# A change to a kernel

A Trainium2 kernel in raw Bass. Each change is traced through the code before it is run; then its result is given, and at the end why.

## The inputs

The reference program's inputs, by name, type and shape:

~~~text
x: float32 [4, 512, 128]
ctx_1024: float32 [4, 32, 128]
mask_SxS2_bk0: bool [512, 32]
g_xattn: float32 [2]
g_ffn: float32 [2]
L0_xattn_Wq: float32 [128, 128]
L0_xattn_Wkv: float32 [128, 256]
L0_ffn_Wr: float32 [8, 128]
L0_ffn_Wqkv: float32 [8, 128, 384]
L0_ffn_Wo: float32 [8, 128, 128]
L1_xattn_Wq: float32 [128, 128]
L1_xattn_Wk: float32 [128, 128]
L1_xattn_Wv: float32 [128, 128]
L1_xattn_Wo: float32 [128, 128]
L1_ffn_ln_gamma: float32 [128]
L1_ffn_ln_beta: float32 [128]
L1_ffn_router_w: float32 [8, 128]
L1_ffn_gate_up_w: float32 [8, 768, 128]
L1_ffn_down_w: float32 [8, 128, 384]
L1_ffn_shared_gate_up_w: float32 [256, 128]
L1_ffn_shared_down_w: float32 [128, 128]
~~~

## The kernel

This version passes the check below. Parts that the changes do not touch are left out, as marked.

~~~python
from contextlib import ExitStack
import numpy as np
import concourse.bass as bass
from concourse import mybir
F32 = mybir.dt.float32
F16 = mybir.dt.float16
BF16 = mybir.dt.bfloat16
I32 = mybir.dt.int32
U32 = mybir.dt.uint32
ALU = mybir.AluOpType
ACT = mybir.ActivationFunctionType
AX = mybir.AxisListType
ds = bass.ds
P = 128
B, S, D = 4, 512, 128
T = S // P
NT = B * T
KC = 32
E = 8
J = S // E
H = 16
HD = D // H
HC = P // KC
NC = H // HC
NROT = 64
FF = 384
FC = FF // P
NF = 2 * FC
WS = 256.0
TP = 2 * P
DT = TP // P
NS = NT - DT
REG = NS * P + TP
TILES = (2 * NS * P + E * (TP - 1)) // TP
LISTED = TILES - E
ROUNDS = -(-LISTED // 8)
TTAB = 8 * ROUNDS
PAY_W = D + 3
LN_EPS = 1e-5
TOPV = -3.0e38
NQ = 2 * D + D + 1
W_QK = 0
W_GU = W_QK + E * 2 * D
W_DN = W_GU + E * 2 * FF
W_SG = W_DN + E * FC * D
W_SD = W_SG + 2 * D
W_END = W_SD + D
CH = 512
CHUNKS = -(-W_END // CH)
GROUPS = ((0, 4), (4, 8), (8, 12), (12, NS), (NS, NT))
SPARSE = len(GROUPS) - 1
GROUP_OF_LAST = {hi - 1: g for g, (lo, hi) in enumerate(GROUPS)}
TURN_BANK = ((6, 7), (6, 7), (6, 7), (0, 1), (4, 5))
DENSE_FIRST = 3
WEIGHTED = (2, 0, 1)
DOWN_IN_6 = (1, 3)
STEPS = [("shared", b) for b in range(B)] + [("dense", e) for e in range(DENSE_FIRST)] + [("rows", n) for n in range(TILES)] + [("dense", e) for e in range(DENSE_FIRST, E)]
STEP_OF = {n: s for s, (kind, n) in enumerate(STEPS) if kind == "rows"}
LAST_ROWS = STEP_OF[TILES - 1]
DIAGONALS = [(t, c) for t in range(3 * T) for c in range(2)]
DIAGONAL_AT = {STEP_OF[1] + i: DIAGONALS[i:i + 1] for i in range(16)}
DIAGONAL_AT.update({STEP_OF[17] + i: DIAGONALS[16 + 2 * i:18 + 2 * i] for i in range(4)})
GATE_BANK = {0: 2, 1: 0, 2: 4}
EARLY = 12
AT_ONCE = 3
LOW_FIRST = 7
WLOAD = 4
WRING = 3 * WLOAD
NX = E * B // 2
TAB_BANK = (2, 6, 5, 7)
A_EVERY = 3
A_PE = {"xt": 6, "scores": 8, "et": 10, "mix": 12, "xt2": 21, "logits": 22}
A_ACT = {"norm": 2, "xt_out": 3, "exp": 6, "et_out": 7, "norm2": 15, "xt2_out": 18, "high": 61}
A_DVE = {"stats": -23, "shift": 13, "sum": 13, "add": 18}
A_POOL = {"rstd": -44, "rstd2": 11, "low": 28}
X_EVERY = 3
X_PE = {"project": 0, "turn": 6, "scores": 6.5, "et": 11, "mix": 14}
X_ACT = {"rows": 2, "turn_out": 4.5, "exp": 6, "et_out": 10.5, "high": 15}
X_DVE = {"rotate": 0, "max": 6, "scale": 7, "low": 16}
C_EVERY = 1
C_PE = {"first_key": -5.25, "scatter": -5.2, "keys": -5.1, "xt": 0.5, "scores": 1.6, "et": 3, "pv": 4, "ot": 5.5, "w": 6, "turn": 9.1,
        "logits": 10.5, "rank": 11.4}
C_ACT = {"early_chunk": -4.9, "keys_out": -4.8, "last_key_out": -1.95, "first_norm": -1.9, "chunk": -1.15, "norm": 1.1, "xt_out": 1.8, "exp": 3.2, "e1t": 4.5, "ont": 6.5, "norm2": 8,
         "high": 8.6, "turn_out": 10.8}
C_DVE = {"residual": -4.8, "shift": 1.9, "over_sum": 4.4, "add": 6.3, "affine": 7.6, "low": 8.9,
         "route": 10.9, "slots": 12}
C_POOL = {"rstd": -4.6, "early_low": -5.3, "low": -0.9, "rstd2": 6.5, "send": 12.5, "send2": 16.1}
C_FIRST = 3
C_PE_AT = {("turn", 11): 19.95, ("logits", 11): 20.6, ("turn", 13): 21.2, ("logits", 13): 21.4, ("rank", 11): 21.5,
           ("turn", 15): 22.2, ("logits", 15): 22.5, ("rank", 13): 22.6}
C_ACT_AT = {("turn_out", 11): 20.55, ("norm2", 13): 20.7, ("high", 13): 20.9, ("turn_out", 13): 21.6,
            ("norm2", 15): 21.9, ("high", 15): 22.1, ("turn_out", 15): 22.3}
C_DVE_AT = {("affine", 13): 20.8, ("low", 13): 21.0, ("route", 11): 21.4, ("slots", 11): 21.6,
            ("affine", 15): 22.0, ("low", 15): 22.1, ("route", 13): 22.2,
            ("route", 15): 22.5, ("slots", 13): 22.9}
C_POOL_AT = {("rstd2", 13): 19.4, ("rstd2", 15): 21.5, ("send2", 7): 21.6, ("send", 11): 21.7, ("send2", 11): 21.8, ("send", 13): 21.9}
FILL_LOAD, FILL_NORM, FILL_CROSS, FILL_SELECT, FILL_ROUND = 10, 4, 2, 3, 4
C_ID, C_HM, C_HR, C_S, C_STP, C_EREG, C_I8, C_P8, C_2T = 0, 128, 144, 160, 208, 256, 264, 272, 280
C_END = C_2T + NT
G_ID, G_IOTA, G_TRIG, G_COMB, G_TRI, G_ONE = 0, 128, 192, 704, 832, 960
G_END = 1088
def skewed(n, every, at, moved={}):
    return [(stage, i) for _, i, stage in sorted((moved.get((stage, i), every * i + slot), i, stage)
                                                 for stage, slot in at.items() for i in range(n))]
def build(nc, x_in, ctx_in, mask_in, gx_in, gf_in, wq0_in, wkv0_in, wr0_in, wv0_in, wo0_in, wk1_in,
          wq1_in, wv1_in, wo1_in, gamma_in, beta_in, router_in, wbig_in, c32_in, c16_in, cbf_in,
          pad_in, out):
    disp = nc.dram_tensor("dispatched_rows", ((E + 1) * REG, PAY_W), F32).ap()
    ytok = nc.dram_tensor("expert_rows", (2 * B * S, D), F32).ap()
# ... lines 110 to 112 left out
    with ExitStack() as ctx:
        def sb(name, shape, dt=F32):
            return ctx.enter_context(nc.sbuf_tensor(name, shape, dt))
        def sem(name):
            return ctx.enter_context(nc.semaphore(name))
        psum = ctx.enter_context(nc.psum_tensor("bank", [P, 8 * 512], F32))
        bank = [psum[:, i * 512:(i + 1) * 512] for i in range(8)]
# ... lines 120 to 169 left out
        tab = region_t[:, 0:E * 2 * D].rearrange("p (e h d) -> p e h d", e=E, h=2)
        pay = region_t[:, :].rearrange("p (n w) -> p n w", w=PAY_W)
        es = sb("cross_sub", [P, B, T, KC])
        nm = sb("neg_max", [P, B, T])
# ... lines 174 to 212 left out
        on = xf[:, 2 * P:4 * P].rearrange("p (r n) -> p r n", r=2)
# ... lines 214 to 219 left out
        rsum = sb("r_sum", [P, NT])
        ptop = sb("r_ptop", [P, NT, 2])
        ntg = sb("minus_tanh_gate", [P, 1])
        rtop = sb("r_top", [P, NT, 8])
        ridx = sb("r_idx", [P, T, 8], U32)
        gdif = sb("top2_difference_of", [P, NT])
        gone = sb("second_share", [P, NT])
        gate = sb("gates", [P, NT, 2])
        efd = sb("dense_expert_of", [P, DT, 2])
        ohd = sb("dense_one_hot", [P, DT, 2, E])
        dgate = sb("dense_gates", [P, DT, 2])
        comb = sb("dense_share", [P, DT, E])
        ef = sb("expert_of", [P, T, 2])
        oh = sb("one_hot", [P, T, 2, E])
        msel = sb("routed", [P, NT, E], F16)
        rk = sb("rank_row", [P, T, E])
        ohr = sb("one_hot_row", [P, T, 2, E])
        slotf = sb("slot_f", [P, T, 2])
        slot = sb("slot", [P, NT, 2], I32)
        tsum = sb("tile_sum", [P, E])
        base = sb("routed_before", [P, B + 1, E], F16)
        cnt = sb("count", [P, E])
        cnti = sb("count_i", [P, E], I32)
        ntil = sb("tiles_of", [P, E])
        ncum = sb("tiles_upto", [P, E])
        ge, gn = (wf[:, (8 + i) * CH:(8 + i) * CH + TTAB * E].rearrange("p (s e) -> p s e", e=E) for i in range(2))
        te = sb("tile_expert", [P, TTAB])
        tb = sb("tiles_before", [P, TTAB])
        trow = sb("tile_row", [P, TTAB])
        trow_i = sb("tile_row_i", [P, TTAB], I32)
        tw = sb("tile_window", [P, ROUNDS, 8])
        tpack = sb("tile_pack", [P, ROUNDS])
        te_i = sb("tile_pack_i", [P, ROUNDS], I32)
        onee = sb("ones_e", [P, E])
        padt = sb("pad_rows", [P, PAY_W])
        HB = 2 * FF
        xd = wf[:, 0:8 * PAY_W].rearrange("p (r h w) -> p r h w", r=4, h=2)
        dst = sb("slot_dest", [P, TILES, 2], I32)
        xdt = wf[:, 8 * PAY_W:8 * PAY_W + 2 * TP].bitcast(F16).rearrange("p (r n) -> p r n", r=2)
        sil = region_w[:, 0:2 * HB].rearrange("p (r n) -> p r n", r=2)
        diag = [xh[:, :, :], region_s[:, :].bitcast(F32).rearrange("p (t d) -> p t d", d=D)]
        hid = xf[:, 0:2 * HB].rearrange("p (r n) -> p r n", r=2)
        hsplit = region_k[:, 0:3, :].rearrange("p a b -> p (a b)").bitcast(F16).rearrange("p (r n) -> p r n", r=2)
        xt_ps = bank[6][:, 0:TP].bitcast(F16)
        yv = [region_k[:, 3, r * TP:(r + 1) * TP] for r in range(2)] + [xf[:, 2 * HB + r * TP:2 * HB + (r + 1) * TP] for r in range(2)]
        x_loaded = [sem(f"x_loaded{b}") for b in range(B)]
        ctx_loaded = sem("ctx_loaded")
# ... lines 267 to 356 left out
        cross1_mixed = sem("cross1_mixed")
        cross1_over_sum = sem("cross1_over_sum")
        cross1_turned = sem("cross1_turned")
        cross1_turned_out = sem("cross1_turned_out")
        cross1_projected = sem("cross1_projected")
        cross1_added = sem("cross1_added")
        ffn_stats = sem("ffn_stats")
        ffn_normed = sem("ffn_normed")
        ffn_rstd = sem("ffn_rstd")
        ffn_affine = sem("ffn_affine")
        ffn_high = sem("ffn_high")
        ffn_low = sem("ffn_low")
        ffn_turned = sem("ffn_turned")
        ffn_turned_out = sem("ffn_turned_out")
        route_logits = sem("route_logits")
        logits_read = sem("logits_read")
        route_exp = sem("route_exp")
        top2_difference = sem("top2_difference")
        top2_tanh = sem("top2_tanh")
        routed_marked = sem("routed_marked")
        route_ranks = sem("route_ranks")
        slots_ready = sem("slots_ready")
        sent = sem("sent")
        router_split = sem("router_split")
        counts_made = sem("counts_made")
        tiles = sem("tiles")
        padded = sem("padded")
        rows_loaded = [sem(f"rows_loaded{r}") for r in range(4)]
        dest_ready = sem("dest_ready")
        rows_turned = sem("rows_turned")
        rows_turned_out = sem("rows_turned_out")
        gate_made = sem("gate_made")
        up_made = sem("up_made")
        silu_done = sem("silu_done")
        hidden_done = sem("hidden_done")
        hidden_high = sem("hidden_high")
        hidden_low = sem("hidden_low")
        down_made = sem("down_made")
        rows_ready = sem("rows_ready")
        rows_sent = [sem(f"rows_sent{r}") for r in range(4)]
        sum_done = sem("sum_done")
        gates_done = sem("gates_done")
        gate_diagonals = sem("gate_diagonals")
        rows_weighted = sem("rows_weighted")
        def columns(s):
            return S if STEPS[s][0] == "shared" else HB
        def gate_up_bank(s):
            return GATE_BANK.get(s, 3 * ((s + 1) % 2))
        def gate_ps(s):
            c = gate_up_bank(s) * 512
            return psum[:, c:c + columns(s)]
        def up_ps(s):
            c = gate_up_bank(s) * 512 + columns(s)
            return psum[:, c:c + columns(s)]
        SUM_BANK = 3 - gate_up_bank(len(STEPS) - 1)
        def down_bank(s):
            return bank[6] if s in DOWN_IN_6 else bank[7]
        def wait(eng, s, v):
            if not isinstance(v, int) or v > 0:
                eng.wait_ge(s, v)
        block = ctx.enter_context(nc.Block())
        @block.sync
        def _(eng):
# ... lines 420 to 430 left out
            eng.dma_start(c16[:, :], c16_in).then_inc(c16_loaded, 16)
            eng.dma_start(cbf[:, :], cbf_in).then_inc(c16_loaded, 16)
            eng.dma_start(wk1[:, :], wk1_in).then_inc(layer1_loaded, 16)
            eng.dma_start(wq1[:, :], wq1_in).then_inc(layer1_loaded, 16)
            eng.dma_start(wv1[:, :], wv1_in).then_inc(layer1_loaded, 16)
            eng.dma_start(wo1[:, :], wo1_in).then_inc(layer1_loaded, 16)
            eng.dma_start(gamma[:, :], gamma_in.rearrange("(a n) -> a n", a=1).partition_broadcast(P)).then_inc(layer1_loaded, 16)
            eng.dma_start(beta[:, :], beta_in.rearrange("(a n) -> a n", a=1).partition_broadcast(P)).then_inc(layer1_loaded, 16)
            eng.dma_start(router[:, :], router_in).then_inc(layer1_loaded, 16)
            eng.dma_start(mask8[:, :, :], mask_in).then_inc(layer1_loaded, 16)
            for i in range(len(w_loaded)):
                lo, hi = i * WLOAD * CH, min((i + 1) * WLOAD * CH, W_END)
                at = lo % (WRING * CH)
                if i >= WRING // WLOAD:
                    eng.wait_ge(w_low_done, (i + 1) * WLOAD - WRING)
                eng.dma_start(wf[:, at:at + hi - lo], wbig_in[:, lo:hi]).then_inc(w_loaded[i], 16)
            eng.dma_start(padt[:, :], pad_in).then_inc(padded, 16)
            eng.wait_ge(padded, 16)
            for e in range(E + 1):
                n = (REG if e < E else TP) // P
                eng.dma_start(disp[e * REG:e * REG + n * P, :].rearrange("(n p) w -> p n w", p=P),
                              padt[:, :].rearrange("p (n w) -> p n w", n=1).to_broadcast((P, n, PAY_W))).then_inc(padded, 16)
            eng.wait_ge(w_low_done, CHUNKS)
            eng.wait_ge(sent, 16 * 2 * NS)
            for n in range(TILES):
                wait(eng, rows_turned, n - 3)
                wait(eng, dest_ready, n - 3)
                if n == E:
                    eng.wait_ge(tiles, 2)
                row = n * REG if n < E else eng.value_load(trow_i[0:1, n - E:n - E + 1], min_val=0, max_val=E * REG)
                eng.dma_start(xd[:, n % 4, :, :], disp[ds(row, TP), :].rearrange("(h p) w -> p h w", p=P)).then_inc(rows_loaded[n % 4], 16)
            for r in range(4):
                eng.wait_ge(rows_sent[r], 32 * len(range(r, TILES, 4)))
            for g in (2, 3, 0, 1):
                n = slice(*GROUPS[g])
                eng.dma_start(yk[:, n, :], ytok_v[:, n, :]).then_inc(x_loaded[g], 16)
            for g, ready, count in ((2, sum_done, 1), (3, sum_done, 2), (SPARSE, rows_ready, len(STEPS)), (0, sum_done, 3),
                                    (1, sum_done, 4)):
                n = slice(*GROUPS[g])
                eng.wait_ge(ready, count)
                eng.dma_start(out_v[:, n, :], x[:, n, :]).then_inc(stored, 16)
            eng.wait_ge(stored, 16 * len(GROUPS))
        @block.scalar
        def _(act):
            act.dma_start(c32[:, :], c32_in).then_inc(c32_loaded, 16)
            nc.scalar.preload_act_table(ACT.Exp)
            act.wait_ge(k0_made, 1)
            act.activation(k0t[:, :], bank[7][:, 0:B * KC], ACT.Copy).then_inc(k0_out, 1)
            def normalise(b, ready, done, tiles=None):
                act.wait_ge(ready, b + 1)
                for t in tiles or range(b * T, (b + 1) * T):
                    last = act.activation(xh[:, t, :], x[:, t, :], ACT.Identity, bias=nmr[:, t:t + 1],
                                          scale=rstd[:, t:t + 1])
                last.then_inc(done, 1)
            def split_high(i):
                if i % WLOAD == 0:
                    act.wait_ge(w_loaded[i // WLOAD], 16)
                n = min(CH, W_END - i * CH)
                r = slice(i % WRING * CH, i % WRING * CH + n)
                act.activation(wf[:, r], wf[:, r], ACT.Copy, scale=WS).then_inc(a_link, 1)
                act.wait_ge(a_link, i + 1)
                act.activation(wh[:, i * CH:i * CH + n], wf[:, r], ACT.Copy).then_inc(w_high_done, 1)
# ... lines 493 to 578 left out
            for stage, t in skewed(NT, C_EVERY, C_ACT, C_ACT_AT):
                b, g = t // T, GROUP_OF_LAST.get(t)
                lo, hi = GROUPS[g] if g is not None else (0, 0)
                if stage == ("early_chunk" if t < C_FIRST else "chunk") and EARLY + t < CHUNKS:
                    split_high(EARLY + t)
                elif stage == "keys_out" and t < B - 1 or stage == "last_key_out" and t == 0:
                    c = t if stage == "keys_out" else B - 1
                    act.wait_ge(wqk1_made, c + 1)
                    act.activation(a1[:, c, :], bank[2 + c][:, :], ACT.Copy).then_inc(wqk1_out, 1)
# ... lines 588 to 609 left out
                elif stage == "high" and g is not None:
                    act.wait_ge(ffn_affine, g + 1)
                    act.activation(pay[:, lo:hi, 0:D // 2].bitcast(F16), xh[:, lo:hi, :], ACT.Copy).then_inc(ffn_high, 1)
                elif stage == "turn_out" and g is not None:
                    for h in range(2):
                        act.wait_ge(ffn_turned, 2 * g + h + 1)
                        act.activation(ntt[:, h, lo * P:hi * P], bank[TURN_BANK[g][h]][:, 0:(hi - lo) * P],
                                       ACT.Copy).then_inc(ffn_turned_out, 1)
            act.wait_ge(logits_read, len(GROUPS))
            act.activation(prob[:, :, :], prob[:, :, :], ACT.Exp, scale=1.0 / WS)
            act.activation(ptop[:, :, :], ptop[:, :, :], ACT.Exp, scale=1.0 / WS).then_inc(route_exp, 1)
            nc.scalar.preload_act_table(ACT.Silu)
            def rows_out_of(s):
                act.wait_ge(rows_turned, STEPS[s][1] + 1)
                wait(act, up_made, s - 1)
                act.activation(xdt[:, s % 2, :], xt_ps, ACT.Copy).then_inc(rows_turned_out, 1)
            for s in range(-2, len(STEPS)):
                v = s % 2
                ahead = STEPS[s + 2] if s + 2 < len(STEPS) else ("", 0)
                late = ahead[1] < 2
                if ahead[0] == "rows" and not late:
# ... lines 631 to 646 left out
                for t, c in DIAGONAL_AT.get(s, ()):
                    if (t, c) == (0, 0):
                        act.wait_ge(gates_done, 1)
                        act.wait_ge(ffn_low, len(GROUPS))
                    act.activation(diag[c][:, t, :], ident, ACT.Copy, scale=gate[:, t, c:c + 1]).then_inc(gate_diagonals, 1)
        @block.gpsimd
        def _(pool):
            links = [0]
            def link(ins):
                links[0] += 1
                ins.then_inc(g_link, 1)
                pool.wait_ge(g_link, links[0])
            def bcp(ap, n):
                p, a = ap.shape
                return ap.rearrange("p (a o) -> p a o", o=1).to_broadcast((p, a, n))
            pool.memset(wr0[:, E:KC], 0.0).then_inc(router_padded, 1)
            link(pool.memset(mhalf[:, :], -0.5))
            def rstd_of(b, ready, done, tiles=None):
                n = slice(*(tiles or (b * T, (b + 1) * T)))
                pool.wait_ge(ready, b + 1)
                pool.tensor_scalar(nmr[:, n], mv[:, n, 0], -1.0, 0.0, ALU.mult, ALU.add)
                link(pool.tensor_scalar(ve[:, n], mv[:, n, 1], LN_EPS, 1.0, ALU.add, ALU.mult))
                link(pool.tensor_tensor(rstd[:, n], ve[:, n], mhalf[:, n], ALU.pow))
                pool.tensor_tensor(nmr[:, n], nmr[:, n], rstd[:, n], ALU.mult).then_inc(done, 1)
            def split_low(i):
                pool.wait_ge(w_high_done, i + 1)
                n = min(CH, W_END - i * CH)
                r = slice(i % WRING * CH, i % WRING * CH + n)
                c = slice(i * CH, i * CH + n)
                pool.tensor_tensor(wl[:, c], wf[:, r], wh[:, c], ALU.subtract).then_inc(w_low_done, 1)
# ... lines 677 to 695 left out
            pool.wait_ge(one_hot_made, NT)
            for b in range(B):
                pool.tensor_tensor(vblk[:, b, :, 0:HD], vrep[:, b, :].rearrange("p (h d) -> p h d", d=HD),
                                   bcp(c32[:, C_HR:C_HR + H], HD), ALU.mult)
                pool.tensor_copy(vblk[:, b, :, HD], c32[:, C_HR:C_HR + H]).then_inc(v_blocks_done, 1)
            for n in range(NX):
                q = n % 4
                pool.wait_ge(rope_products, n + 1)
                wait(pool, qk_turned, n - 3)
                pool.tensor_tensor(qk[:, q, :, 0:NROT], rpa[:, q, :, :], rpb[:, q, :, :], ALU.add).then_inc(rope_done, 1)
                if n >= 2 and LOW_FIRST + n - 2 < EARLY:
                    split_low(LOW_FIRST + n - 2)
            pool.wait_ge(gathered, B)
            pool.wait_ge(one_hot_turned, NT)
            pool.wait_ge(k1_out, 1)
            for b in range(B):
                pool.tensor_tensor(kbl[:, b, :].rearrange("p (h k) -> p h k", k=KC),
                                   k1t[:, b, :].rearrange("p (a k) -> p a k", a=1).to_broadcast((P, H, KC)),
                                   bcp(c32[:, C_HM:C_HM + H], KC), ALU.mult).then_inc(k_blocks_done, 1)
            def send_rows(tiles_of_group):
                for t in tiles_of_group:
                    for c in range(2):
                        pool.indirect_dma_start(disp, bass.IndirectOffsetOnAxis(slot[:, t, c:c + 1].bitcast(U32), 0),
                                                pay[:, t, :], None).then_inc(sent, 16)
            for stage, t in skewed(NT, C_EVERY, C_POOL, C_POOL_AT):
                b, g = t // T, GROUP_OF_LAST.get(t)
                lo, hi = GROUPS[g] if g is not None else (0, 0)
                if stage == "rstd" and t % T == 0:
                    rstd_of(b, pre1_stats, pre1_rstd)
                elif stage == ("early_low" if t < C_FIRST else "low") and EARLY + t < CHUNKS:
                    split_low(EARLY + t)
                elif stage == "rstd2" and g is not None:
                    rstd_of(g, ffn_stats, ffn_rstd, (lo, hi))
                elif stage == "send" and g is not None and g < SPARSE:
                    pool.wait_ge(padded, 16 * (E + 2))
                    pool.wait_ge(slots_ready, g + 1)
                    pool.wait_ge(ffn_high, g + 1)
                    pool.wait_ge(ffn_low, g + 1)
                    send_rows(range(lo, lo + 2))
                elif stage == "send2" and g is not None and g < SPARSE:
                    send_rows(range(lo + 2, hi))
            for n in range(TILES):
                pool.wait_ge(dest_ready, n + 1)
                pool.wait_ge(rows_ready, STEP_OF[n] + 1)
                for h in range(2):
                    pool.indirect_dma_start(ytok, bass.IndirectOffsetOnAxis(dst[:, n, h:h + 1].bitcast(U32), 0),
                                            yv[n % 4][:, h * D:(h + 1) * D], None,
                                            bounds_check=2 * B * S - 1, oob_is_err=False).then_inc(rows_sent[n % 4], 16)
        @block.vector
        def _(dve):
            links = [0]
            def link(ins):
                links[0] += 1
                ins.then_inc(v_link, 1)
                dve.wait_ge(v_link, links[0])
            def norm_stats(b, done):
                for t in range(b * T, (b + 1) * T):
                    last = dve.bn_stats(st[:, t, :], x[:, t, :])
                link(last)
                for t in range(b * T, (b + 1) * T):
                    last = dve.bn_aggr(mv[:, t, :], st[:, t, :])
                last.then_inc(done, 1)
            def bc(ap, n):
                p, a = ap.shape
                return ap.rearrange("p (a o) -> p a o", o=1).to_broadcast((p, a, n))
# ... lines 761 to 785 left out
            for r in range(J // 8):
                src = work if r else bank[2][:, :]
                link(dve.max(top8[:, :], src))
                dve.match_replace(work, top8[:, :], src, TOPV).then_inc(top_round, 1)
# ... lines 790 to 819 left out
                    def table(c0, w):
                        return tab[:, e:e + 1, h, c0:c0 + w].to_broadcast((P, 2, w))
# ... lines 822 to 846 left out
            dve.tensor_reduce(anyk[:, :], maskf[:, :, :], AX.X, ALU.max)
            dve.memset(base[:, 0, :], 0.0)
            dve.memset(onee[:, :], 1.0)
            dve.tensor_scalar(ntg[:, :], tg[:, 3:4], -1.0, None, ALU.mult)
            link(dve.tensor_scalar(tgw[:, :], tg[:, 3:4], 1.0 / WS, None, ALU.mult))
            link(dve.tensor_scalar(router16[:, 0, :], router[:, :], WS, None, ALU.mult))
            dve.scalar_tensor_tensor(router16[:, 1, :], router[:, :], WS, router16[:, 0, :], ALU.mult,
                                     ALU.subtract).then_inc(router_split, 1)
            dve.tensor_copy(pay[:, :, D], c32[:, C_2T:C_2T + NT])
            dve.memset(pay[:, :, D + 2], 0.0)
            for stage, t in skewed(NT, C_EVERY, C_DVE, C_DVE_AT):
                b, g = t // T, GROUP_OF_LAST.get(t)
                lo, hi = GROUPS[g] if g is not None else (b * T, (b + 1) * T)
                n, w = slice(lo, hi), hi - lo
                if stage == "residual" and t % T == 0:
# ... lines 862 to 898 left out
                elif stage == "low" and g is not None:
                    dve.wait_ge(ffn_high, g + 1)
                    dve.tensor_tensor(pay[:, n, D // 2:D].bitcast(F16), xh[:, n, :], pay[:, n, 0:D // 2].bitcast(F16),
                                      ALU.subtract).then_inc(ffn_low, 1)
                elif stage == "route" and g is not None:
# ... lines 904 to 907 left out
                    link(last)
                    chosen, hot = (ef, oh) if g < SPARSE else (efd, ohd)
                    for u in range(w):
                        last = dve.max_index(ridx[:, u, :], rtop[:, lo + u, :], l3[:, u, :])
                    if g == SPARSE:
                        dve.tensor_tensor(ptop[:, :, :], rtop[:, :, 0:2], rtop[:, :, 0:1].to_broadcast((P, NT, 2)), ALU.subtract)
                    last = dve.tensor_tensor(prob[:, n, :], l3, rtop[:, n, 0:1].to_broadcast((P, w, E)), ALU.subtract)
                    last.then_inc(logits_read, 1)
                    dve.wait_ge(logits_read, g + 1)
                    link(dve.tensor_copy(chosen[:, 0:w, :], ridx[:, 0:w, 0:2]))
                    if g < SPARSE:
                        dve.tensor_copy(pay[:, n, D + 1], ef[:, 0:w, 1])
                    link(dve.tensor_tensor(hot[:, 0:w, :, :].rearrange("p t c e -> p (t c) e"),
                                           c32[:, C_I8:C_I8 + E].rearrange("p (a e) -> p a e", a=1).to_broadcast((P, 2 * w, E)),
                                           bc(chosen[:, 0:w, :].rearrange("p t c -> p (t c)"), E), ALU.is_equal))
                    if g < SPARSE:
                        link(dve.tensor_tensor(msel[:, n, :], oh[:, 0:w, 0, :], oh[:, 0:w, 1, :], ALU.add))
                        link(dve.tensor_reduce(tsum[:, :], msel[:, n, :].rearrange("p t e -> p e t"), AX.X, ALU.add))
                        dve.tensor_tensor(base[:, g + 1, :], base[:, g, :], tsum[:, :], ALU.add).then_inc(routed_marked, 1)
                elif stage == "slots" and g is not None and g < SPARSE:
                    dve.wait_ge(route_ranks, g + 1)
                    link(dve.tensor_tensor(rk[:, 0:w, :], bank[TURN_BANK[g][1]][:, 0:w * E].rearrange("p (t e) -> p t e", e=E),
                                           c32[:, C_EREG:C_EREG + E].rearrange("p (a e) -> p a e", a=1).to_broadcast((P, w, E)),
                                           ALU.add))
                    for c in range(2):
                        last = dve.tensor_tensor(ohr[:, 0:w, c, :], oh[:, 0:w, c, :], rk[:, 0:w, :], ALU.mult)
                    link(last)
                    link(dve.tensor_reduce(slotf[:, 0:w, :], ohr[:, 0:w, :, :], AX.X, ALU.add))
                    dve.tensor_copy(slot[:, n, :], slotf[:, 0:w, :]).then_inc(slots_ready, 1)
            def over_tiles(v):
                return v.rearrange("p (a e) -> p a e", a=1).to_broadcast((P, TTAB, E))
            def tiles_counted():
                dve.wait_ge(counts_made, 1)
                dve.tensor_copy(cnt[:, :], bank[6][:, 0:E]).then_inc(tiles, 1)
            def tiles_numbered():
                dve.wait_ge(tiles, 1)
                link(dve.tensor_scalar(cnti[:, :], cnt[:, :], -1.0, 0.0, ALU.add, ALU.max))
                link(dve.tensor_scalar(cnti[:, :], cnti[:, :], 8, None, ALU.logical_shift_right))
                link(dve.tensor_copy(ntil[:, :], cnti[:, :]))
                link(dve.tensor_tensor_scan(ncum[:, :], onee[:, :], ntil[:, :], 0.0, ALU.mult, ALU.add))
            def tiles_placed():
                link(dve.tensor_tensor(ge[:, :, :], bc(c32[:, C_S:C_S + TTAB], E), over_tiles(ncum[:, :]), ALU.is_ge))
                link(dve.tensor_reduce(te[:, :], ge[:, :, :], AX.X, ALU.add))
                link(dve.tensor_tensor(gn[:, :, :], ge[:, :, :], over_tiles(ntil[:, :]), ALU.mult))
                link(dve.tensor_reduce(tb[:, :], gn[:, :, :], AX.X, ALU.add))
            def windows_packed():
                link(dve.scalar_tensor_tensor(trow[:, :], tb[:, :], -float(TP), c32[:, C_STP:C_STP + TTAB], ALU.mult, ALU.add))
                link(dve.scalar_tensor_tensor(trow[:, :], te[:, :], float(REG), trow[:, :], ALU.mult, ALU.add))
                dve.tensor_scalar(trow_i[:, :], trow[:, :], float(E * REG), None, ALU.min).then_inc(tiles, 1)
                link(dve.tensor_scalar(tw[:, :, :], te[:, :].rearrange("p (i j) -> p i j", j=8), float(E - 1), None, ALU.min))
                link(dve.tensor_tensor(tw[:, :, :], tw[:, :, :],
                                       c32[:, C_P8:C_P8 + 8].rearrange("p (a j) -> p a j", a=1).to_broadcast((P, ROUNDS, 8)),
                                       ALU.mult))
                link(dve.tensor_reduce(tpack[:, :], tw[:, :, :], AX.X, ALU.add))
                dve.tensor_copy(te_i[:, :], tpack[:, :]).then_inc(tiles, 1)
            def top2_apart():
                dve.wait_ge(route_exp, 1)
                link(dve.tensor_reduce(rsum[:, :], prob[:, :, :], AX.X, ALU.add))
                link(dve.reciprocal(rsum[:, :], rsum[:, :]))
                link(dve.tensor_tensor(ptop[:, :, :], ptop[:, :, :], bc(rsum[:, :], 2), ALU.mult))
                dve.tensor_tensor(gdif[:, :], ptop[:, :, 1], ptop[:, :, 0], ALU.subtract).then_inc(top2_difference, 1)
            def gates_of_all():
# ... lines 970 to 973 left out
                dve.wait_ge(gates_done, 1)
                link(dve.tensor_scalar(dgate[:, :, :], gate[:, NS:NT, :], 1.0 / WS, None, ALU.mult))
                for u in range(DT):
                    last = dve.tensor_scalar(comb[:, u, :], ohd[:, u, 0, :], dgate[:, u, 0:1], None, ALU.mult)
# ... lines 978 to 985 left out
            def slot_dest(n):
                dve.wait_ge(rows_loaded[n % 4], n // 4 * 16 + 16)
                expert = float(n) if n < E else te[:, n - E:n - E + 1]
                dve.scalar_tensor_tensor(dst[:, n, :], xd[:, n % 4, :, D + 1], expert, xd[:, n % 4, :, D],
                                         ALU.is_equal, ALU.add).then_inc(dest_ready, 1)
            def add_weighted(g, o):
                n = slice(*GROUPS[g])
                dve.wait_ge(rows_weighted, WEIGHTED.index(g) + 1)
                dve.tensor_tensor(x[:, n, :].rearrange("p t d -> p (t d)"), x[:, n, :].rearrange("p t d -> p (t d)"),
                                  bank[o][:, :], ALU.add).then_inc(sum_done, 1)
            def sum_rows(g):
                dve.wait_ge(x_loaded[g], 32)
                for c in range(2):
                    for t in range(*GROUPS[g]):
                        last = dve.scalar_tensor_tensor(x[:, t, :], yk[:, t, c * D:(c + 1) * D], gate[:, t, c:c + 1], x[:, t, :],
                                                        ALU.mult, ALU.add)
                    if c == 0:
                        link(last)
                last.then_inc(sum_done, 1)
            for s in range(len(STEPS) + 2):
# ... lines 1006 to 1015 left out
                if 0 <= s - 2:
                    kind, n = STEPS[s - 2]
                    dve.wait_ge(down_made, s - 1)
                    if kind == "rows":
                        wait(dve, rows_sent[n % 4], n // 4 * 32)
                        dve.tensor_scalar(yv[n % 4], bank[7][:, 0:TP], 1.0 / WS, None, ALU.mult).then_inc(rows_ready, 1)
                    elif kind == "shared":
                        xf32 = x[:, n * T:(n + 1) * T, :].rearrange("p t d -> p (t d)")
                        dve.scalar_tensor_tensor(xf32, down_bank(s - 2)[:, :], tgw[:, :], xf32, ALU.mult, ALU.add).then_inc(rows_ready, 1)
                    else:
                        dve.wait_ge(rows_ready, s - 2)
                        for u in range(DT):
                            last = dve.scalar_tensor_tensor(x[:, NS + u, :], down_bank(s - 2)[:, u * D:(u + 1) * D], comb[:, u, n:n + 1],
                                                            x[:, NS + u, :], ALU.mult, ALU.add)
                        last.then_inc(rows_ready, 1)
                if s < len(STEPS):
# ... lines 1032 to 1043 left out
        def _(pe):
            gu_w = [w[:, W_GU:W_DN].rearrange("p (e n) -> p e n", e=E) for w in (wh, wl)]
            dn_w = [w[:, W_DN:W_SG].rearrange("p (e n) -> p e n", e=E) for w in (wh, wl)]
            def mm(o, l, r, start=True, stop=True):
                return pe.matmul(o, l, r, start=start, stop=stop)
            def fillers(o, n):
                for _ in range(n):
                    mm(o, fill[:, 0:P], fill[:, P:P + 512])
# ... lines 1052 to 1133 left out
            pe.wait_ge(chosen_out, 1)
            tri, one = c16[:, G_TRI:G_TRI + P], c16[:, G_ONE:G_ONE + P]
            for t in range(T):
                o = bank[1][:, P + t * B * E:P + (t + 1) * B * E]
                last = mm(o, tri, selt[:, t * B * E:(t + 1) * B * E], True, t == 0)
                for u in range(t):
                    last = mm(o, one, selt[:, u * B * E:(u + 1) * B * E], False, u == t - 1)
            last.then_inc(slots_counted, 1)
            pe.wait_ge(sel_low, B)
# ... lines 1143 to 1215 left out
            for stage, t in skewed(NT, C_EVERY, C_PE, C_PE_AT):
                b, g = t // T, GROUP_OF_LAST.get(t)
                lo, hi = GROUPS[g] if g is not None else (0, 0)
                if stage == "scatter" and t % T == 0:
                    pe.wait_ge(mixed_low, E // 2)
# ... lines 1221 to 1227 left out
                elif stage in ("first_key", "keys") and t == 0:
                    pe.wait_ge(qk_turned_out, NX)
                    pe.wait_ge(slot_exp_out, NX)
                    for c in range(1) if stage == "first_key" else range(1, B):
                        pe.wait_ge(k_blocks_done, c + 1)
                        mm(bank[2 + c][:, :], wq1[:, :], kbl[:, c, :]).then_inc(wqk1_made, 1)
# ... lines 1234 to 1265 left out
                elif stage == "turn" and g is not None:
# ... lines 1267 to 1270 left out
                    elif TURN_BANK[g] == (0, 1):
                        pe.wait_ge(pre1_turned_out, NT)
                        pe.wait_ge(cross1_shifted, NT)
                    else:
                        pe.wait_ge(cross1_turned_out, NT)
                        pe.wait_ge(cross1_added, NT)
                    for h, s in ((0, ffn_high), (1, ffn_low)):
                        pe.wait_ge(s, g + 1)
                        for u in range(hi - lo):
                            w = pay[:, lo + u, h * (D // 2):(h + 1) * (D // 2)].bitcast(F16)
                            last = mm(bank[TURN_BANK[g][h]][:, u * P:(u + 1) * P], w, ident16)
                        last.then_inc(ffn_turned, 1)
                elif stage == "logits" and g is not None:
                    pe.wait_ge(ffn_turned_out, 2 * g + 2)
                    pe.wait_ge(router_split, 1)
                    for u in range(hi - lo):
                        c = slice((lo + u) * P, (lo + u + 1) * P)
                        o = bank[TURN_BANK[g][0]][:, u * E:(u + 1) * E]
                        mm(o, ntt[:, 0, c], router16[:, 0, :], True, False)
                        mm(o, ntt[:, 0, c], router16[:, 1, :], False, False)
                        last = mm(o, ntt[:, 1, c], router16[:, 0, :], False, True)
                    last.then_inc(route_logits, 1)
                elif stage == "rank" and g is not None and g < SPARSE:
                    pe.wait_ge(routed_marked, g + 1)
                    for u in range(hi - lo):
                        o = bank[TURN_BANK[g][1]][:, u * E:(u + 1) * E]
                        mm(o, tri, msel[:, lo + u, :], True, False)
                        for v in range(u):
                            mm(o, one, msel[:, lo + v, :], False, False)
                        last = mm(o, one, base[:, g, :], False, True)
                    last.then_inc(route_ranks, 1)
                    if g == SPARSE - 1:
                        mm(bank[6][:, 0:E], one, base[:, SPARSE, :]).then_inc(counts_made, 1)
            pe.wait_ge(w_low_done, CHUNKS)
            window = pe.alloc_register("window")
            def load_window(i):
                pe.reg_load(window, te_i[0:1, ds(i, 1)])
            def experts():
                word = pe.snap(window, min_val=0, max_val=8 ** 8 - 1)
                return [(word >> (3 * j)) & (E - 1) for j in range(8)]
            def of_expert(v, expert, c, n):
                return v[:, expert, c:c + n] if isinstance(expert, int) else v[:, ds(expert, 1), c:c + n].rearrange("p e n -> p (e n)")
            def turn(n):
                pe.wait_ge(rows_loaded[n % 4], n // 4 * 16 + 16)
                wait(pe, rows_turned_out, n)
                for k in range(2):
                    for h in range(2):
                        w = xd[:, n % 4, h, k * (D // 2):(k + 1) * (D // 2)].bitcast(F16)
                        last = pe.transpose(xt_ps[:, k * TP + h * P:k * TP + (h + 1) * P], w, ident16)
                last.then_inc(rows_turned, 1)
            def gate_up(s, expert):
                kind, n = STEPS[s]
                if kind == "rows":
                    w = [[of_expert(v, expert, i * P, P) for v in gu_w] for i in range(NF)]
                    pe.wait_ge(rows_turned_out, n + 1)
                    xa, xb = xdt[:, s % 2, 0:TP], xdt[:, s % 2, TP:2 * TP]
                elif kind == "dense":
                    w = [[v[:, n, i * P:(i + 1) * P] for v in gu_w] for i in range(NF)]
                    xa, xb = (ntt[:, h, NS * P:NT * P] for h in range(2))
                else:
                    w = [[v[:, W_SG + i * D:W_SG + (i + 1) * D] for v in (wh, wl)] for i in range(2)]
                    xa, xb = (ntt[:, h, n * S:(n + 1) * S] for h in range(2))
# ... lines 1333 to 1335 left out
                elif s == 1:
                    pe.wait_ge(slots_ready, SPARSE)
                elif s == 2:
                    pe.wait_ge(logits_read, len(GROUPS))
                if kind == "shared":
                    pe.wait_ge(ffn_turned_out, 2 * (n + 1 if n < B - 1 else len(GROUPS)))
                wait(pe, hidden_done, s - 1)
                m = xa.shape[1]
                for i in range(len(w)):
# ... lines 1345 to 1347 left out
                    last = mm(o, w[i][1], xa, False, True)
                    if i == (FC if len(w) == NF else 0):
                        last.then_inc(gate_made, 1)
                last.then_inc(up_made, 1)
            def down(s, expert):
# ... lines 1353 to 1355 left out
                elif kind == "dense":
                    w = [[v[:, n, i * D:(i + 1) * D] for v in dn_w] for i in range(FC)]
                else:
                    w = [[v[:, W_SD:W_SD + D] for v in (wh, wl)]]
                pe.wait_ge(hidden_low, s + 1)
                if s == DOWN_IN_6[0]:
                    pe.wait_ge(tiles, 1)
                wait(pe, rows_ready, s - 1 if s <= DOWN_IN_6[-1] + 1 else s)
                m = columns(s) // len(w)
                for h in range(m // P):
# ... lines 1366 to 1373 left out
            def weigh(g, o):
                pe.wait_ge(x_loaded[g], 32)
                pe.wait_ge(gate_diagonals, len(DIAGONALS))
                for u, t in enumerate(range(*GROUPS[g])):
                    for c in range(2):
                        last = mm(bank[o][:, u * D:(u + 1) * D], diag[c][:, t, :], yk[:, t, c * D:(c + 1) * D], c == 0, c == 1)
                last.then_inc(rows_weighted, 1)
# ... lines 1381 to 1383 left out
            def expert_of(s):
                kind, n = STEPS[s]
                if kind != "rows":
                    return None
                if n < E:
                    return n
                return e[n % 8] if n // 8 == n_window else before[n % 8]
            n_window = 0
            for s in range(len(STEPS)):
                ahead = STEPS[s + 2] if s + 2 < len(STEPS) else ("", 0)
                late = s == first - 1
                if late:
# ... lines 1396 to 1398 left out
                if s + 1 < len(STEPS) and STEPS[s + 1][0] == "rows":
                    n = STEPS[s + 1][1]
                    if n == E - 1:
                        pe.wait_ge(tiles, 3)
                        load_window(0)
                    elif n >= E and n % 8 == 0:
# ... lines 1405 to 1422 left out
def constants():
# ... lines 1424 to 1428 left out
    c32[:, C_S:C_S + TTAB] = np.arange(TTAB)
    c32[:, C_STP:C_STP + TTAB] = TP * (1 + np.arange(TTAB))
    c32[:, C_EREG:C_EREG + E] = REG * np.arange(E)
    c32[:, C_I8:C_I8 + E] = np.arange(E)
# ... lines 1433 to 1449 left out
    for c in range(P):
        kind, f = c // half, c % half
        comb[:, c] = (r == f) * (p // (2 * half) == (kind >= 2)) * (-1 if kind == 2 else 1)
    c16[:, G_COMB:G_COMB + P] = comb
    c16[:, G_TRI:G_TRI + P] = p[:, None] < p
# ... lines 1455 to 1481 left out
def kernel(**inputs):
    import concourse.bacc as bacc
    from concourse.bass_utils import run_bass_kernel_spmd
    nc = bacc.Bacc("TRN2", target_bir_lowering=False, num_devices=1)
    arrays, args = {}, []
    for n, v in enumerate(laid_out(inputs)):
        v = np.ascontiguousarray(v)
        arrays[f"in{n}"] = v
        args.append(nc.dram_tensor(f"in{n}", v.shape, mybir.dt.from_np(v.dtype), kind="ExternalInput").ap())
    args.append(nc.dram_tensor("out", (B, S, D), F32, kind="ExternalOutput").ap())
    build(nc, *args)
    return run_bass_kernel_spmd(nc, [arrays], core_ids=[0]).results[0]["out"]
~~~

## The check

Each version is built for the chip and then run in the instruction-level simulator with its race detector on. The run must end, and the outputs must be finite and agree with the reference within bounds. A version can fail by a data race, a semaphore race, a deadlock, NaN or inf, wrong values, a read of memory that it has not written, or a refusal by the build. The simulator fills memory that was never written with NaN and refuses most reads of bytes that still belong to an earlier tile.

## Change 1, to the kernel above

~~~diff
--- before.py
+++ after.py
@@ -51,9 +51,10 @@
 SPARSE = len(GROUPS) - 1
 GROUP_OF_LAST = {hi - 1: g for g, (lo, hi) in enumerate(GROUPS)}
 TURN_BANK = ((6, 7), (6, 7), (6, 7), (0, 1), (4, 5))
-DENSE_FIRST = 3
+DENSE_FIRST = 2
 WEIGHTED = (2, 0, 1)
 DOWN_IN_6 = (1, 3)
+LAST_SENDS = 16 * 2 * (NS - GROUPS[SPARSE - 1][0])
 STEPS = [("shared", b) for b in range(B)] + [("dense", e) for e in range(DENSE_FIRST)] + [("rows", n) for n in range(TILES)] + [("dense", e) for e in range(DENSE_FIRST, E)]
 STEP_OF = {n: s for s, (kind, n) in enumerate(STEPS) if kind == "rows"}
 LAST_ROWS = STEP_OF[TILES - 1]
@@ -240,6 +241,9 @@
         base = sb("routed_before", [P, B + 1, E], F16)
         cnt = sb("count", [P, E])
         cnti = sb("count_i", [P, E], I32)
+        need = sb("sends_needed", [P, E])
+        needi = sb("sends_needed_i", [P, E], I32)
+        all_sent = sb("all_sent", [P, 1])
         ntil = sb("tiles_of", [P, E])
         ncum = sb("tiles_upto", [P, E])
         ge, gn = (wf[:, (8 + i) * CH:(8 + i) * CH + TTAB * E].rearrange("p (s e) -> p s e", e=E) for i in range(2))
@@ -377,6 +381,8 @@
         route_ranks = sem("route_ranks")
         slots_ready = sem("slots_ready")
         sent = sem("sent")
+        last_sent = sem("last_sent")
+        rows_needed = sem("rows_needed")
         router_split = sem("router_split")
         counts_made = sem("counts_made")
         tiles = sem("tiles")
@@ -451,11 +457,15 @@
                 eng.dma_start(disp[e * REG:e * REG + n * P, :].rearrange("(n p) w -> p n w", p=P),
                               padt[:, :].rearrange("p (n w) -> p n w", n=1).to_broadcast((P, n, PAY_W))).then_inc(padded, 16)
             eng.wait_ge(w_low_done, CHUNKS)
-            eng.wait_ge(sent, 16 * 2 * NS)
+            eng.wait_ge(sent, 16 * 2 * GROUPS[SPARSE - 1][0])
+            eng.wait_ge(rows_needed, 1)
             for n in range(TILES):
                 wait(eng, rows_turned, n - 3)
                 wait(eng, dest_ready, n - 3)
-                if n == E:
+                if n < E:
+                    eng.wait_ge(rows_needed, eng.value_load(needi[0:1, n:n + 1], min_val=1, max_val=2))
+                elif n == E:
+                    eng.wait_ge(rows_needed, 2)
                     eng.wait_ge(tiles, 2)
                 row = n * REG if n < E else eng.value_load(trow_i[0:1, n - E:n - E + 1], min_val=0, max_val=E * REG)
                 eng.dma_start(xd[:, n % 4, :, :], disp[ds(row, TP), :].rearrange("(h p) w -> p h w", p=P)).then_inc(rows_loaded[n % 4], 16)
@@ -716,7 +726,7 @@
                 for t in tiles_of_group:
                     for c in range(2):
                         pool.indirect_dma_start(disp, bass.IndirectOffsetOnAxis(slot[:, t, c:c + 1].bitcast(U32), 0),
-                                                pay[:, t, :], None).then_inc(sent, 16)
+                                                pay[:, t, :], None).then_inc(sent if t < GROUPS[SPARSE - 1][0] else last_sent, 16)
             for stage, t in skewed(NT, C_EVERY, C_POOL, C_POOL_AT):
                 b, g = t // T, GROUP_OF_LAST.get(t)
                 lo, hi = GROUPS[g] if g is not None else (0, 0)
@@ -734,6 +744,9 @@
                     send_rows(range(lo, lo + 2))
                 elif stage == "send2" and g is not None and g < SPARSE:
                     send_rows(range(lo + 2, hi))
+            pool.wait_ge(rows_needed, 1)
+            pool.wait_ge(last_sent, LAST_SENDS)
+            pool.memset(all_sent[:, :], 1.0).then_inc(rows_needed, 1)
             for n in range(TILES):
                 pool.wait_ge(dest_ready, n + 1)
                 pool.wait_ge(rows_ready, STEP_OF[n] + 1)
@@ -938,7 +951,9 @@
                 return v.rearrange("p (a e) -> p a e", a=1).to_broadcast((P, TTAB, E))
             def tiles_counted():
                 dve.wait_ge(counts_made, 1)
-                dve.tensor_copy(cnt[:, :], bank[6][:, 0:E]).then_inc(tiles, 1)
+                link(dve.tensor_scalar(need[:, :], bank[6][:, 0:E], float(TP), 1.0, ALU.is_lt, ALU.add))
+                dve.tensor_copy(needi[:, :], need[:, :]).then_inc(rows_needed, 1)
+                dve.tensor_copy(cnt[:, :], bank[6][:, E:2 * E]).then_inc(tiles, 1)
             def tiles_numbered():
                 dve.wait_ge(tiles, 1)
                 link(dve.tensor_scalar(cnti[:, :], cnt[:, :], -1.0, 0.0, ALU.add, ALU.max))
@@ -1300,7 +1315,7 @@
                         last = mm(o, one, base[:, g, :], False, True)
                     last.then_inc(route_ranks, 1)
                     if g == SPARSE - 1:
-                        mm(bank[6][:, 0:E], one, base[:, SPARSE, :]).then_inc(counts_made, 1)
+                        mm(bank[6][:, 0:2 * E], one, base[:, SPARSE - 1:SPARSE + 1, :].rearrange("p g e -> p (g e)")).then_inc(counts_made, 1)
             pe.wait_ge(w_low_done, CHUNKS)
             window = pe.alloc_register("window")
             def load_window(i):
~~~

### Trace

1. The hunks in order.
- `DENSE_FIRST` goes 3 to 2, which moves every row step one earlier. `LAST_SENDS` is new.
- `need`, `needi` and `all_sent` are new SBUF tensors. `last_sent` and `rows_needed` are new semaphores.
- Sync waits for `sent` of the first groups, then for `rows_needed`, and for a per-expert loaded value.
- Pool splits the scatter increments between `sent` and `last_sent`, then adds two waits and a memset.
- `tiles_counted` on DVE reads 2E columns of bank 6. The PE count matmul is widened to 2E columns.

2. Constants. NT=16, DT=2, NS=14, so `GROUPS` is (0,4),(4,8),(8,12),(12,14),(14,16) and SPARSE=4. `LAST_SENDS` = 32*(14-12) = 64. TILES = (3584+2040)//256 = 21. STEPS has 4+2+21+6 = 33 entries, as before. Row 0 moves from step 7 to step 6. The length is unchanged, so `SUM_BANK` does not move.

3. Do the send counts match? Groups 0..2 issue 12*2 DMAs, giving 384 = 16*2*12, all on `sent`. Group 3 issues `range(12, 14)`, four DMAs, giving 64 on `last_sent`; its `send2` range is empty. The full totals are awaited in both cases, so partial completion counts cannot satisfy them.

4. Is the count used for the early load right? `base[:, 3]` holds the marks of tiles 0..11 and `base[:, 4]` those of tiles 0..13. The matmul with `one` writes columns 0:8 from base 3 and 8:16 from base 4. `cnt` now reads `E:2 * E`, the full count. `base[:, SPARSE - 1:SPARSE + 1, :]` is contiguous in a [P, 5, 8] tensor, and `routed_marked` for g=3 orders both parts. The output is 16 fp32 columns of one bank, which is legal.

5. Does need=1 mean that the first 256 rows are written? `need` = (count<256)+1. Ranks add `base[:, g, :]`, so group 3 ranks of an expert start at its count over groups 0..2. With that count at 256 or more, group 3 writes only rows from 256 up in the region, and the load of `row = n * REG`, 256 rows, is byte-disjoint from it. With a smaller count the wait is for 2, after all scatters. The bytes are right in both cases. The DMAs are nevertheless unordered on one DRAM tensor, which is harmless only where accesses are compared by actual address.

6. Is `rows_needed` racy? DVE makes it 1 on the copy to `needi`. Pool waits for 1 and for `last_sent` 64, then makes it 2. The two increments are ordered. Sync reads `needi[0:1, n:n + 1]` after the wait for 1, so the bytes exist. `link` orders `need` before the copy. `all_sent` is written and never read.

7. Can the new waits form a cycle? Pool reaches them after all chunks and sends. `tiles_counted` needs only `counts_made`; it must precede the release of down(1), which waits for `tiles` 1. Row loads are first needed around step 6. Its call site is left out, but down(1) places it before DVE can evacuate step 1, so no printed cycle appears.

8. Is bank 6 still safe for the counts? `need` reads it first, then `cnt` reads it with `.then_inc(tiles, 1)`, and down(1) waits for `tiles` 1. The `link` completes the first read. This closes.

9. Parities. `xdt[:, s % 2, :]` is written by `rows_out_of(s)` and read in `gate_up(s)`, the same s. `yv[n % 4]` goes by n, and row evacuation reads `bank[7]`. Steps 1 and 3 are shared, so `DOWN_IN_6` names the same steps. `DIAGONAL_AT` moves by one with its `gates_done` wait. Dense step 4 still needs `comb` at the same place. These agree.

10. `DENSE_FIRST` also moves the first writes of `xt_ps = bank[6][:, 0:TP]`. What orders turn(0) behind the DVE read of down(3), which used bank 6? `turn` waits only for `rows_loaded` and, for n=0, nothing of `rows_turned_out`. The load depends on scatters, weights and counts, not on DVE's evacuation of step 3.

11. The remaining order comes through PE's earlier waits. Down waits `s - 1 if s <= DOWN_IN_6[-1] + 1 else s`. Down(4) takes `rows_ready` ≥ 3, so only steps 0..2 are evacuated. Down(5) takes ≥ 5, the first that covers step 3.

12. PE's loop has `late = s == first - 1`. With `first` as the first row step, that was s=6 and is now s=5. The loop looks ahead to `STEPS[s + 1]`, which fits gate_up(s+1). Before, the turn at s=6 came in the same iteration as down(5) and its `rows_ready` 5. Now the turn at s=5 comes behind down(4) and its `rows_ready` 3.

13. Does another wait cover it? gate_up(5) waits `hidden_done` ≥ 4, a product of DVE iteration 3, and gate_up(6) waits ≥ 5, from iteration 4. DVE evacuates step 3 in iteration 5 (`STEPS[s - 2]`), after both. down(4) waits for `hidden_low` 5, whose place is left out; only if it follows the iteration 5 evacuation would it help. No printed wait closes this.

14. The consequence: PE can write bank 6 while DVE reads the shared output of batch 3 from it. The Trainium skill's PSUM page says that two engines on one bank and quadrant are not arbitrated and collide. Lines 1396 to 1398 and 1405 to 1422 are left out and could hold a direct wait.

15. Ranking. The counting and semaphores of the early load hold. The bank 6 order lost by moving row 0 one step earlier is the leading fault, with the unordered `disp` scatter and load as a second exposure of the same kind. Both would be reported as a data race. A deadlock is less likely. The forecast is a data race, held loosely because PE's loop is partly unseen.

Verdict before the run: it fails with a data race (chance of passing: 42 in 100).

### Result

The version passed the check. It also gave the right result on a Trainium2 chip.

## Why change 1 passed

A near version failed with a semaphore race:

~~~text
SemaphoreRace: SP (I-107) waits for semaphore $223 last_sent >= 1, which can be met by Pool (I-1756) (incremented it to 16) and also by Pool (I-1765) (incremented it to 64): on hardware the wait may pass after either.
~~~

From that version to this one:

~~~diff
--- before.py
+++ after.py
@@ -244,4 +244,5 @@
         need = sb("sends_needed", [P, E])
         needi = sb("sends_needed_i", [P, E], I32)
+        all_sent = sb("all_sent", [P, 1])
         ntil = sb("tiles_of", [P, E])
         ncum = sb("tiles_upto", [P, E])
@@ -382,5 +383,5 @@
         sent = sem("sent")
         last_sent = sem("last_sent")
-        last_needed = sem("last_needed")
+        rows_needed = sem("rows_needed")
         router_split = sem("router_split")
         counts_made = sem("counts_made")
@@ -458,12 +459,12 @@
             eng.wait_ge(w_low_done, CHUNKS)
             eng.wait_ge(sent, 16 * 2 * GROUPS[SPARSE - 1][0])
-            eng.wait_ge(last_needed, 1)
+            eng.wait_ge(rows_needed, 1)
             for n in range(TILES):
                 wait(eng, rows_turned, n - 3)
                 wait(eng, dest_ready, n - 3)
                 if n < E:
-                    eng.wait_ge(last_sent, eng.value_load(needi[0:1, n:n + 1], min_val=1, max_val=LAST_SENDS))
+                    eng.wait_ge(rows_needed, eng.value_load(needi[0:1, n:n + 1], min_val=1, max_val=2))
                 elif n == E:
-                    eng.wait_ge(last_sent, LAST_SENDS)
+                    eng.wait_ge(rows_needed, 2)
                     eng.wait_ge(tiles, 2)
                 row = n * REG if n < E else eng.value_load(trow_i[0:1, n - E:n - E + 1], min_val=0, max_val=E * REG)
@@ -744,4 +745,7 @@
                 elif stage == "send2" and g is not None and g < SPARSE:
                     send_rows(range(lo + 2, hi))
+            pool.wait_ge(rows_needed, 1)
+            pool.wait_ge(last_sent, LAST_SENDS)
+            pool.memset(all_sent[:, :], 1.0).then_inc(rows_needed, 1)
             for n in range(TILES):
                 pool.wait_ge(dest_ready, n + 1)
@@ -948,6 +952,6 @@
             def tiles_counted():
                 dve.wait_ge(counts_made, 1)
-                link(dve.tensor_scalar(need[:, :], bank[6][:, 0:E], float(TP), float(LAST_SENDS - 1), ALU.is_lt, ALU.mult))
-                dve.tensor_scalar(needi[:, :], need[:, :], 1.0, None, ALU.add).then_inc(last_needed, 1)
+                link(dve.tensor_scalar(need[:, :], bank[6][:, 0:E], float(TP), 1.0, ALU.is_lt, ALU.add))
+                dve.tensor_copy(needi[:, :], need[:, :]).then_inc(rows_needed, 1)
                 dve.tensor_copy(cnt[:, :], bank[6][:, E:2 * E]).then_inc(tiles, 1)
             def tiles_numbered():
~~~

The riskiest place is SP's data-dependent wait. `rows_needed` has two single increments in a forced order. DVE's copy into `needi` makes it 1. Pool runs `pool.wait_ge(rows_needed, 1)` and `pool.wait_ge(last_sent, LAST_SENDS)` before its memset makes it 2. A loaded 1 is therefore met only by DVE and a loaded 2 only by Pool. The 2 implies that all four last scatters landed (4*16 = 64).

The near version let SP wait on `last_sent` itself, with a loaded value of 1 or 64. The message names that wait at >= 1, which I-1756 (to 16) or I-1765 (to 64) can meet. The scatters' increments are not ordered with each other, so the wait identifies none of them. The passing version reads `last_sent` only at its full total. That the wait may pass after either increment comes from the message; that only the full count means landed data comes from the Trainium skill's DMA page.

Skipping the last scatters is sound by the code: `need` is 1 only when the count in `base[:, 3]` is at least 256. Group 3 ranks add `base[:, g, :]`, so its rows start at 256 or above, outside the 256 rows loaded at `n * REG`. Which experts take that branch is not printed.

The trace in hindsight. Steps 12 to 14 went wrong; the waits read in steps 10 and 11 are as printed. Step 12 assumed that "the turn at s=5 comes behind down(4)". The printed `late = s == first - 1` gives the iteration, not the turn's place within it, so step 13's "No printed wait closes this" did not show a race.

The printed waits show how a turn behind down(5) is safe: `wait(pe, rows_ready, s - 1 if s <= DOWN_IN_6[-1] + 1 else s)` asks for 5 there, and the evacuation of step 3 is increment 4. The simulator pass shows that the run had an order; which wait gave it is not pinned. The passing version does not have the forecast race in the checked run.

Step 15 ranked the `disp` overlap as a second exposure, although step 5 had shown the bytes disjoint. Step 6 closed the semaphore correctly but did not name the hazard it avoids, a small wait on a counter fed by several scatters. The counts in steps 2 and 3 hold.

To carry over. When a wait value is loaded at run time, check for each value it can take that every increment the wait does not count is ordered after the wait or after the increments it counts. If several DMAs with no order between them feed the counter, await their full total on one engine and let that engine raise a separate semaphore.
